# A change to a kernel

A Trainium2 kernel in Tile for eight cores. Each change is traced through the code before it is run; then its result is given, and at the end why.

## The inputs

From the reference program:

~~~python
kernel_name = 'mk_adaln_attn_ffn_d1_seqx_r8_fb44ea'
~~~

The reference program's inputs, by name, type and shape, before any split over the cores:

~~~text
x: bfloat16 [64, 32, 512]
cond_128: bfloat16 [64, 128]
fside_S_0: bfloat16 [32]
L0_cond_W0: bfloat16 [128, 128]
L0_cond_b0: bfloat16 [128]
L0_cond_W1: bfloat16 [128, 128]
L0_cond_b1: bfloat16 [128]
L0_cond_W2: bfloat16 [128, 8]
L0_cond_b2: bfloat16 [8]
L0_cond_weight: bfloat16 [8, 32, 32, 1]
L0_cond_bias_k: bfloat16 [8, 32]
L0_attn_Wq: bfloat16 [512, 512]
L0_attn_Wkv: bfloat16 [512, 32]
L0_attn_Wo: bfloat16 [512, 512]
L0_cond2_weight: bfloat16 [32, 8, 9]
L0_cond2_c_weight: bfloat16 [32, 128]
L0_ffn_W_org: bfloat16 [512, 512]
L0_ffn_lora_down: bfloat16 [8, 512, 64]
L0_ffn_lora_up: bfloat16 [8, 64, 512]
L0_ffn_lora_keys: bfloat16 [8, 128]
L0_ffn_Wq: bfloat16 [128, 512]
~~~

## The kernel

This version passes the check below.

~~~python
import ml_dtypes
import numpy as np
import concourse.bass as bass
from concourse import mybir
from concourse.libnrt import PhysicalAddress, logical_to_physical_core_id
from concourse.replica_groups import get_dma_mask_from_physical
BF = mybir.dt.bfloat16
FP = mybir.dt.float32
HF = mybir.dt.float16
ACTF = mybir.ActivationFunctionType
ALU = mybir.AluOpType
AX = mybir.AxisListType
ET = mybir.EngineType
def input_shard_spec():
    return {
        "x": (("core_a", "core_b", "hbm"), None, None),
        "cond_128": (("core_a", "core_b", "hbm"), None),
    }
def _const_tables():
    p = np.arange(128)
    a = np.zeros((128, 270), np.float32)
    a[:, 0:128] = np.eye(128)
    a[:, 128:132] = (p[:, None] // 32) == np.arange(4)[None, :]
    a[:, 132:136] = 0.25 * (((p[:, None] // 16) % 4) == np.arange(4)[None, :])
    a[:, 136:140] = ((p[:, None] % 32) // 8) == np.arange(4)[None, :]
    a[:, 140:142] = ((p[:, None] // 32) % 2) == np.arange(2)[None, :]
    a[:, 142:270] = (p[:, None] % 32) == (p[None, :] % 32)
    sel = np.zeros((8, 256), np.float32)
    for t in range(2):
        sel[:, 128 * t:128 + 128 * t] = np.arange(8)[:, None] == (4 * t + p[None, :] // 32)
    slopes = np.array([(2.0 ** (-0.25)) ** (i + 1) for i in range(32)], np.float32)
    q = np.arange(32)
    rel = (q[None, :] - q[:, None]).astype(np.float32)
    bias = slopes[None, :, None] * rel[:, None, :]
    bias = np.where((q[None, :] <= q[:, None])[:, None, :], bias, -1e30)
    hi = bias.astype(ml_dtypes.bfloat16)
    lo = np.where(bias > -1e29, bias - hi.astype(np.float32), 0.0)
    b = np.zeros((128, 512), np.float32)
    for j in range(2):
        hs = [8 * n + 4 * j + i for n in (0, 2, 1, 3) for i in range(4)]
        b[64 * j:64 * j + 32] = hi.astype(np.float32)[:, hs].reshape(32, 512)
        b[64 * j + 32:64 * j + 64] = lo[:, hs].reshape(32, 512)
    def split3(z):
        r = []
        for _ in range(3):
            w = z.astype(ml_dtypes.bfloat16).astype(np.float32)
            r.append(w)
            z = z - w
        return np.stack(r)
    c = np.zeros((70, 1152), np.float32)
    for gq in range(8):
        h = 8 * (0, 2, 1, 3)[gq % 4] + 4 * (gq // 4) + p // 32
        k = p % 32
        sl = slice(128 * gq, 128 * gq + 128)
        c[0:16, sl] = np.arange(16)[:, None] == (4 * (gq % 4) + p // 32)[None, :]
        c[32:64, sl] = q[:, None] == k[None, :]
        c[64:67, sl] = split3((slopes[h] * k).astype(np.float32))
        c[67:70, sl] = split3(-slopes[h])
    c[32:64, 1024:] = np.where(q[:, None] > (p % 32)[None, :], -1e30, 0.0)
    c[64:67, 1024:] = 1.0
    c[67:70, 1024:] = (p % 32)[None, :]
    return tuple(z.astype(ml_dtypes.bfloat16) for z in (a, b, sel, c))
def kernel(tc, ins, outs):
    nc = tc.nc
    v, s, g, t_, y_ = nc.vector, nc.scalar, nc.gpsimd, nc.tensor, nc.sync
    out = outs[0]
    ta, tb, ts, tl = _const_tables()
    ca_d = nc.inline_tensor(ta, name="const_a")
    cs_d = nc.inline_tensor(ts, name="const_s")
    cb_d = nc.inline_tensor(tb, name="const_b")
    cl_d = nc.inline_tensor(tl, name="const_l")
    with (
        tc.tile_pool(name="sb", bufs=1) as sb,
        tc.tile_pool(name="psum", bufs=1, space=bass.MemoryType.PSUM) as pp,
    ):
        def sbt(name, shape, dt=BF):
            return sb.tile(shape, dt, name=name, tag=name)
        def ps(t, shape=(128, 512), dt=FP):
            return pp.tile(list(shape), dt, name=f"w{t}", tag=f"w{t}", bufs=2)
        def ps2(t):
            return pp.tile([128, 512], FP, name=f"S{t}", tag=f"S{t}", bufs=2)
        def bc(ap, dim, n):
            a = ap.unsqueeze(dim)
            sh = list(a.shape)
            sh[dim] = n
            return a.broadcast_to(sh)
        recv = [[sbt(f"recv{k}{d}", [128, 4, 256]) for d in range(2)] for k in range(4)]
        osb = [sbt(f"osb{k}", [128, 256]) for k in range(4)]
        condT, cond = sbt("condT", [128, 8]), sbt("cond", [8, 128])
        W0, W1b, W2b = sbt("W0", [128, 128]), sbt("W1b", [128, 128]), sbt("W2b", [128, 8])
        W2, fs = sbt("W2", [128, 8], FP), sbt("fs", [32, 1])
        b0, b1, b2 = sbt("b0", [1, 128]), sbt("b1", [1, 128]), sbt("b2", [1, 8])
        ca, cb, csel = sbt("ca", [128, 270]), sbt("cb", [128, 512]), sbt("csel", [8, 256])
        cl = sbt("cl", [70, 1152])
        p32, p32c = sbt("p32", [32, 8, 33]), sbt("p32c", [32, 200])
        x = [sbt(f"x{t}", [128, 512]) for t in range(2)]
        Wq, Wkv, Wo = sbt("Wq", [128, 4, 512]), sbt("Wkv", [128, 4, 32]), sbt("Wo", [128, 4, 512])
        Worg, down, up = sbt("Worg", [128, 4, 512]), sbt("down", [128, 8, 4, 64]), sbt("up", [128, 4, 512])
        Wqf, keys = sbt("Wqf", [128, 512]), sbt("keys", [8, 128])
        ones = sbt("ones", [128, 128])
        xp = [sbt(f"xp{t}", [128, 520]) for t in range(2)]
        ysr = [sbt(f"ysr{t}", [128, 4, 4, 32]) for t in range(2)]
        xr = ins["x"].rearrange("(t b) s h -> t (b s) h", t=2)
        dum = sbt("dum", [128, 1], FP)
        v.memset(dum[:], 0.0)
        v.memset(ones[:], 1.0)
        s.activation(dum[:], dum[:], ACTF.Gelu)
        y_.dma_start(out=condT[:], in_=ins["cond_128"].rearrange("b d -> d b"))
        y_.dma_start(out=W0[:], in_=ins["L0_cond_W0"][:, :])
        y_.dma_start(out=b0[:], in_=ins["L0_cond_b0"][:].unsqueeze(0))
        y_.dma_start(out=W1b[:], in_=ins["L0_cond_W1"][:, :])
        y_.dma_start(out=b1[:], in_=ins["L0_cond_b1"][:].unsqueeze(0))
        y_.dma_start(out=p32[:, :, 0:32], in_=ins["L0_cond_weight"].rearrange("k o i one -> o k (i one)"))
        y_.dma_start(out=ca[:], in_=ca_d[:, :])
        y_.dma_start(out=x[0][:], in_=xr[0])
        y_.dma_start(out=Wkv[:], in_=ins["L0_attn_Wkv"].rearrange("(c p) n -> p c n", p=128))
        y_.dma_start(out=x[1][:], in_=xr[1])
        y_.dma_start(out=cb[:], in_=cb_d[:, :])
        y_.dma_start(out=Wq[:], in_=ins["L0_attn_Wq"].rearrange("(c p) n -> p c n", p=128))
        y_.dma_start(out=cl[:], in_=cl_d[:, :])
        y_.dma_start(out=Worg[:], in_=ins["L0_ffn_W_org"].rearrange("(c p) n -> p c n", p=128))
        wor = ins["L0_attn_Wo"].rearrange("(n m e) o -> n e m o", n=2, m=4)
        for n in range(2):
            y_.dma_start(out=Wo[64 * n:64 * n + 64], in_=wor[n])
        y_.dma_start(out=down[:].rearrange("p e c r -> p e (c r)"),
                     in_=ins["L0_ffn_lora_down"].rearrange("e (p c) r -> p e (c r)", c=4))
        y_.dma_start(out=Wqf[:], in_=ins["L0_ffn_Wq"][:, :])
        y_.dma_start(out=up[:], in_=ins["L0_ffn_lora_up"].rearrange("(ch e) r o -> (e r) ch o", e=2))
        g.dma_start(out=W2b[:], in_=ins["L0_cond_W2"][:, :])
        g.dma_start(out=p32[:, :, 32], in_=ins["L0_cond_bias_k"].rearrange("k o -> o k"))
        g.dma_start(out=b2[:], in_=ins["L0_cond_b2"][:].unsqueeze(0))
        g.dma_start(out=csel[:], in_=cs_d[:, :])
        g.dma_start(out=p32c[:, 0:72], in_=ins["L0_cond2_weight"].rearrange("o i t -> o (i t)"))
        g.dma_start(out=p32c[:, 72:200], in_=ins["L0_cond2_c_weight"][:, :])
        g.dma_start(out=fs[:], in_=ins["fside_S_0"][:].unsqueeze(1))
        g.dma_start(out=cond[:], in_=ins["cond_128"][:, :])
        ident = ca[:, 0:128]
        m4, m8, mg, m2 = ca[:, 128:132], ca[:, 132:136], ca[:, 136:140], ca[:, 140:142]
        ind = ca[:, 142:270]
        with (
            tc.collective(replica_groups=[list(range(8))], shared_outs=[r[:] for k in recv for r in k], sems=8) as cc,
            tc.manual_schedule(engines={ET.PE, ET.Activation, ET.DVE, ET.Pool}),
        ):
            warm = ps2(1)
            def spin(n):
                for _ in range(n):
                    t_.matmul(warm[:, 0:128], lhsT=ones[:], rhs=ones[:], start=True, stop=True)
            spin(20)
            p1 = ps(0)
            t_.matmul(p1[:, 0:8], lhsT=W0[:], rhs=condT[:], start=True, stop=False)
            t_.matmul(p1[:, 0:8], lhsT=b0[:], rhs=ones[0:1, 0:8], start=False, stop=True)
            h1, h1h, h1l = sbt("h1", [128, 8], FP), sbt("h1h", [128, 8]), sbt("h1l", [128, 8])
            s.activation(h1h[:], p1[:, 0:8], ACTF.Gelu)
            s.activation(h1[:], p1[:, 0:8], ACTF.Gelu)
            v.tensor_tensor(h1l[:], h1[:], h1h[:], ALU.subtract)
            spin(6)
            p2 = ps(1)
            t_.matmul(p2[:, 0:8], lhsT=b1[:], rhs=ones[0:1, 0:8], start=True, stop=False)
            t_.matmul(p2[:, 0:8], lhsT=W1b[:], rhs=h1h[:], start=False, stop=False)
            t_.matmul(p2[:, 0:8], lhsT=W1b[:], rhs=h1l[:], start=False, stop=True)
            h2 = sbt("h2", [128, 8], FP)
            s.activation(h2[:], p2[:, 0:8], ACTF.Gelu)
            s.activation(dum[:], p2[:, 0:1], ACTF.Exp, scale=0.0)
            v.tensor_copy(W2[:], W2b[:])
            spin(4)
            p3 = ps(0)
            t_.matmul(p3[0:8, 0:8], lhsT=h2[:], rhs=W2[:], start=True, stop=False)
            spin(3)
            t_.matmul(p3[0:8, 0:8], lhsT=ones[0:1, 0:8], rhs=b2[:], start=False, stop=True)
            spin(2)
            prep = ps(1)
            t_.matmul(prep[:, 0:264], lhsT=ind[0:32], rhs=p32[:].rearrange("p k i -> p (k i)"), start=True, stop=True)
            lm = sbt("lm", [8, 1], FP)
            v.tensor_reduce(lm[:], p3[0:8, 0:8], AX.X, ALU.max, negate=True)
            spin(5)
            att16, ls, lr16 = sbt("att16", [8, 8], HF), sbt("ls", [8, 1], FP), sbt("lr16", [8, 1], HF)
            s.activation(att16[:], p3[0:8, 0:8], ACTF.Exp, bias=lm[:], accum_out=ls[:])
            prm = sbt("prm", [128, 8, 33])
            v.tensor_copy(prm[:].rearrange("p k i -> p (k i)"), prep[:, 0:264])
            with nc.allow_low_precision("softmax denominators in fp16, like the weights they scale"):
                v.reciprocal(lr16[:], ls[:])
            patt = ps(0)
            for t in range(2):
                t_.matmul(patt[:, 8 * t:8 * t + 8], lhsT=csel[:, 128 * t:128 * t + 128], rhs=att16[:],
                          start=True, stop=True)
            plr = ps(1)
            for t in range(2):
                t_.matmul(plr[:, t:t + 1], lhsT=csel[:, 128 * t:128 * t + 128], rhs=lr16[:],
                          start=True, stop=True)
            spin(6)
            pm = ps(1)
            t_.matmul(pm[:, 0:200], lhsT=ind[0:32], rhs=p32c[:], start=True, stop=True)
            prm2 = sbt("prm2", [128, 200])
            s.copy(prm2[:], pm[:, 0:200])
            spin(10)
            aggT, dagb = [], []
            attc = sbt("attc", [128, 18], FP)
            lrs = attc[:, 16:18]
            E = sbt("convE", [128, 9, 4, 8])
            wv = prm2[:, 0:72].rearrange("p (i t) -> p t i", i=8)
            m4r = sbt("m4r", [128, 2, 4], FP)
            for t in range(2):
                tmp = sbt(f"aggtmp{t}", [128, 8, 33], FP)
                if t == 0:
                    v.tensor_tensor(tmp[:], prm[:], bc(patt[:, 0:8], 2, 33), ALU.mult)
                    v.tensor_copy(attc[:, 0:16], patt[:, 0:16])
                    v.tensor_copy(lrs, plr[:, 0:2])
                else:
                    g.tensor_tensor(tmp[:], prm[:], bc(attc[:, 8:16], 2, 33), ALU.mult)
                    g.tensor_tensor(E[:], bc(wv, 2, 4), bc(bc(mg, 1, 9), 3, 8), ALU.mult)
                agg = sbt(f"agg{t}", [128, 33], FP)
                v.tensor_reduce(agg[:], tmp[:].rearrange("p k i -> p i k"), AX.X, ALU.add)
                if t == 0:
                    v.tensor_tensor(m4r[:], bc(m4, 1, 2), bc(lrs, 2, 4), ALU.mult)
                agt = sbt(f"agt{t}", [128, 32], FP)
                v.transpose(agt[:], agg[:, 0:32])
                ags = sbt(f"ags{t}", [128, 1], FP)
                v.tensor_tensor(ags[:], agg[:, 32:33], lrs[:, t:t + 1], ALU.mult)
                ab = sbt(f"aggT{t}", [128, 4, 32], HF)
                v.tensor_tensor(ab[:], bc(agt[:], 1, 4), bc(m4r[:, t, :], 2, 32), ALU.mult)
                aggT.append(ab)
                db = sbt(f"dagb{t}", [128, 128], HF)
                s.activation(db[:], ident, ACTF.Copy, scale=ags[:])
                dagb.append(db)
            WkR = sbt("WkR", [128, 4, 128])
            for c in range(4):
                g.tensor_copy(WkR[:, c, :].rearrange("p (h d) -> p h d", h=8), bc(Wkv[:, c, 0:16], 1, 8))
            Rm = [[sbt(f"Rm{t}{j}", [70, 128]) for j in range(2)] for t in range(2)]
            Vb = [sbt(f"Vb{t}", [128, 4, 68]) for t in range(2)]
            ETr, Wc = sbt("convET", [128, 9, 32]), sbt("Wc", [128, 9, 66])
            wsum = sbt("wsum", [128, 9], FP)
            g.dma_start(out=keys[:], in_=ins["L0_ffn_lora_keys"][:, :])
            for t in range(2):
                g.tensor_copy(Vb[t][:, :, 64:68], bc(m4, 1, 4))
                g.memset(xp[t][:, 0:4], 0.0)
                g.memset(xp[t][:, 516:520], 0.0)
            for t in range(2):
                for j in range(2):
                    g.tensor_copy(Rm[t][j][:], cl[:, 1024:1152])
            S = [None, None]
            st = [dict(), dict()]
            def stage_sb(t):
                S[t] = [ps2(t), ps2(t)]
                for hf in range(2):
                    t_.matmul(S[t][hf][:], lhsT=ind[64 * hf:64 * hf + 64],
                              rhs=cb[64 * hf:64 * hf + 64], start=True, stop=True, skip_group_check=True)
            def stage_a(t):
                cT = sbt(f"cT{t}", [128, 4, 128], HF)
                for j in range(2):
                    pcT = ps(t)
                    for k in range(2):
                        c = 2 * j + k
                        t_.matmul(pcT[:, 128 * k:128 * k + 128], lhsT=x[t][:, c * 128:(c + 1) * 128],
                                  rhs=aggT[t][:].rearrange("p b o -> p (b o)"),
                                  start=(k == 0), stop=True, skip_group_check=True)
                    t_.matmul(pcT[:, 0:256].rearrange("p (c n) -> p c n", c=2), lhsT=ones[:], rhs=bc(dagb[t][:], 1, 2),
                              start=False, stop=True, skip_group_check=True)
                    (s.copy, v.tensor_copy)[j](cT[:, 2 * j:2 * j + 2].rearrange("p c n -> p (c n)"), pcT[:, 0:256])
                st[t]["cT"] = cT
            def stage_kv(t):
                cT = st[t]["cT"]
                pkv = (ps2, ps)[t](1)
                for c in range(4):
                    t_.matmul(pkv[:, 0:128], lhsT=WkR[:, c, :], rhs=cT[:, c, :],
                              start=(c == 0), stop=(c == 3))
                for c in range(4):
                    t_.matmul(pkv[:, 128:144], lhsT=cT[:, c, :], rhs=Wkv[:, c, 16:32], start=(c == 0), stop=(c == 3))
                Kb = sbt(f"Kb{t}", [128, 4, 4, 32], HF)
                Vp = sbt(f"Vp{t}", [128, 16], HF)
                Ve = sbt(f"Ve{t}", [128, 4, 16], HF)
                v.tensor_tensor(Kb[:], bc(pkv[:, 0:128].rearrange("p (b k) -> p b k", b=4), 2, 4),
                                bc(bc(m8, 1, 4), 3, 32), ALU.mult)
                v.tensor_copy(Vp[:], pkv[:, 128:144])
                g.tensor_tensor(Ve[:], bc(Vp[:], 1, 4), bc(m4, 2, 16), ALU.mult)
                st[t].update(Ve=Ve, Kb=Kb)
            def stage_q(t, j):
                cT = st[t]["cT"]
                if j == 0:
                    st[t]["qT"] = sbt(f"qT{t}", [128, 4, 128], HF)
                pq, qT = ps(t), st[t]["qT"]
                for i in range(2):
                    n = j + 2 * i
                    for c in range(4):
                        t_.matmul(pq[:, i * 128:(i + 1) * 128], lhsT=Wq[:, c, n * 128:(n + 1) * 128],
                                  rhs=cT[:, c, :], start=(c == 0), stop=(c == 3))
                s.copy(qT[:, 2 * j:2 * j + 2].rearrange("p c n -> p (c n)"), pq[:, 0:256])
            def stage_v():
                pv = ps(1)
                Vr = sbt("Vr", [128, 2, 4, 16], HF)
                for t in range(2):
                    t_.matmul(pv[:, 64 * t:64 * t + 64], lhsT=ind, rhs=st[t]["Ve"][:].rearrange("p b d -> p (b d)"),
                              start=True, stop=True)
                s.copy(Vr[:].rearrange("p t b d -> p (t b d)"), pv[:, 0:128])
                for t in range(2):
                    g.tensor_tensor(Vb[t][:, :, 0:64].rearrange("p b (h d) -> p b h d", h=4), bc(Vr[:, t], 2, 4),
                                    bc(bc(m4, 1, 4), 3, 16), ALU.mult)
            def stage_s(t):
                qT, Kb = st[t]["qT"], st[t]["Kb"]
                for n in range(4):
                    for hf in range(2):
                        for b in range(4):
                            t_.matmul(S[t][hf][32 * b:32 * b + 32, n * 128:n * 128 + 128],
                                      lhsT=qT[64 * hf:64 * hf + 64, n, 32 * b:32 * b + 32],
                                      rhs=Kb[64 * hf:64 * hf + 64, b].rearrange("p h k -> p (h k)"),
                                      start=False, stop=True, skip_group_check=True)
            def stage_stq(t):
                qT, Kb = st[t]["qT"], st[t]["Kb"]
                ST = [ps(t), ps(t)]
                for b in range(4):
                    for j in range(2):
                        t_.matmul(ST[j][:].rearrange("p (n q) -> p n q", n=4)[:, :, 32 * b:32 * b + 32],
                                  lhsT=Kb[64 * j:64 * j + 64, b].rearrange("p h k -> p (h k)"),
                                  rhs=qT[64 * j:64 * j + 64, :, 32 * b:32 * b + 32],
                                  start=(b == 0), stop=True, skip_group_check=True)
                st[t]["ST"] = ST
                st[t]["AT"] = [sbt(f"AT{t}{j}", [128, 4, 128]) for j in range(2)]
            def stage_max(t, j):
                mx = sbt(f"mx{t}{j}", [128, 16])
                s3 = S[t][j][:].rearrange("p (h k) -> p h k", h=16)
                with nc.allow_low_precision("row max rounded to bf16"):
                    v.tensor_reduce(mx[:], s3, AX.X, ALU.max, negate=True)
                st[t][f"mx{j}"] = mx
            def stage_mt(t, j):
                mx = st[t][f"mx{j}"]
                pm = S[t][j][:, 0:64].bitcast(BF)
                t_.transpose(pm[0:16, 0:128], mx[:], ident)
                s.copy(Rm[t][j][0:16, :], pm[0:16, 0:128])
            def stage_ep(t, j):
                ST = st[t]["ST"][j]
                for k in range(4):
                    gq = 4 * j + k
                    t_.matmul(ST[:, 128 * k:128 * k + 128], lhsT=cl[:, 128 * gq:128 * gq + 128], rhs=Rm[t][j][:],
                              start=False, stop=True, skip_group_check=True)
            def stage_ea(t, j):
                s.activation(st[t]["AT"][j][:].rearrange("p g n -> p (g n)"), st[t]["ST"][j][:], ACTF.Exp)
            def stage_av(t, j):
                AT = st[t]["AT"][j]
                if j == 0:
                    st[t]["pO"] = [None, None]
                    st[t]["oT"] = sbt(f"oT{t}", [128, 4, 128])
                pO = st[t]["pO"][j] = ps2(t)
                for k in range(4):
                    for b in range(4):
                        t_.matmul(pO[32 * b:32 * b + 32, 68 * k:68 * k + 68],
                                  lhsT=AT[:, k, 32 * b:32 * b + 32], rhs=Vb[t][:, b, :],
                                  start=True, stop=True, skip_group_check=True)
            def stage_n(t, j):
                po = st[t]["pO"][j][:, 0:272].rearrange("p (g n) -> p g n", g=4)
                rD = sbt(f"rD{t}{j}", [128, 4, 4], FP)
                v.reciprocal(rD[:], po[:, :, 64:68])
                on = sbt(f"on{t}{j}", [128, 256])
                v.tensor_tensor(on[:].rearrange("p (g h d) -> p g h d", g=4, h=4),
                                po[:, :, 0:64].rearrange("p g (h d) -> p g h d", h=4), bc(rD[:], 3, 16), ALU.mult)
                st[t][f"on{j}"] = on
            def stage_ot(t, j):
                on, oT = st[t][f"on{j}"], st[t]["oT"]
                pt = ps(1, (128, 1024), BF)
                for k in range(2):
                    t_.transpose(pt[:, 128 * k:128 * k + 128], on[:, 128 * k:128 * k + 128], ident)
                s.copy(oT[:, j::2], pt[:, 0:256].rearrange("p (c n) -> p c n", c=2))
            def stage_o(t):
                oT = st[t]["oT"]
                px = ps2(t)
                for c in (0, 2, 1, 3):
                    t_.matmul(px[:], lhsT=oT[:, c, :], rhs=Wo[:, c, :], start=(c == 0), stop=(c == 3))
                v.tensor_tensor(xp[t][:, 4:516], px[:], x[t][:], ALU.add)
            def stage_conv(t):
                yT = sbt(f"yT{t}", [128, 4, 128])
                py = [ps2(t), ps2(t)]
                for c in range(4):
                    for tt in range(-1, 9):
                        for r in range(2):
                            rs = slice(64 * r, 64 * r + 64)
                            o = py[r][:, 66 * c:66 * c + 66]
                            if tt < 0:
                                t_.matmul(o, lhsT=ones[rs, :], rhs=dctx[t][rs, :], start=True, stop=False)
                            else:
                                t_.matmul(o, lhsT=xp[t][rs, c + tt:c + tt + 509:4], rhs=Wc[rs, tt, :],
                                          start=False, stop=(tt == 8))
                for r in range(2):
                    pv = py[r][:, 0:264].rearrange("p (c n) -> p c n", c=4)
                    s.copy(ysr[t][:, :, 2 * r:2 * r + 2, 0], pv[:, :, 64:66])
                    s.copy(yT[:, :, 64 * r:64 * r + 64], pv[:, :, 0:64])
                st[t]["yT"] = yT
            def stage_pc(t):
                co = st[t]["co"]
                pC = ps(t)
                for c in range(4):
                    t_.matmul(pC[:, 4 * c:4 * c + 4], lhsT=co[:, 2 * c:2 * c + 2, :].rearrange("p e r -> p (e r)"),
                              rhs=ident[:, 0:128:32], start=True, stop=True)
                Cc = sbt(f"Cc{t}", [128, 16], FP)
                v.tensor_copy(Cc[:], pC[:, 0:16])
                st[t]["Cc"] = Cc
            def stage_router(t):
                pl = ps(t)
                for c in range(4):
                    t_.matmul(pl[:, 0:8], lhsT=ysr[t][:, c].rearrange("p b o -> p (b o)"), rhs=G[:, c, :],
                              start=(c == 0), stop=(c == 3))
                st[t]["pl"] = pl
            def stage_rs(t):
                pl = st[t]["pl"]
                rm = sbt(f"rm{t}", [128, 1], FP)
                v.tensor_reduce(rm[:], pl[:, 0:8], AX.X, ALU.max, negate=True)
                re = sbt(f"re{t}", [128, 8], FP)
                rsum = sbt(f"rsum{t}", [128, 1], FP)
                s.activation(re[:], pl[:, 0:8], ACTF.Exp, bias=rm[:], accum_out=rsum[:])
                rr = sbt(f"rr{t}", [128, 1], FP)
                v.reciprocal(rr[:], rsum[:])
                st[t].update(re=re, rr=rr)
            def stage_co(t):
                re, rr = st[t]["re"], st[t]["rr"]
                co = sbt(f"co{t}", [128, 8, 64])
                v.tensor_scalar(co[:], bc(re[:], 2, 64), rr[:], None, ALU.mult)
                st[t]["co"] = co
            def stage_h(t):
                yT = st[t]["yT"]
                ph = ps(t)
                for n in range(4):
                    for c in range(4):
                        t_.matmul(ph[:, n * 128:(n + 1) * 128],
                                  lhsT=downc[:, c, n * 128:(n + 1) * 128], rhs=yT[:, c, :],
                                  start=(c == 0), stop=(c == 3))
                st[t]["ph"] = ph
            def stage_hs(t):
                ph, Cc = st[t]["ph"], st[t]["Cc"]
                hs = sbt(f"hs{t}", [128, 4, 128])
                v.tensor_tensor(hs[:].rearrange("p c (b n) -> p (c b) n", b=4),
                                ph[:].rearrange("p (cb n) -> p cb n", n=32), bc(Cc[:], 2, 32), ALU.mult)
                st[t]["hs"] = hs
            def stage_base(t):
                yT = st[t]["yT"]
                po = [ps2(t), ps2(t)]
                for c in range(4):
                    for k in range(2):
                        t_.matmul(po[k][:, 0:256], lhsT=yT[:, c, :], rhs=WoT[:, c, 256 * k:256 * k + 256],
                                  start=(c == 0), stop=(c == 3))
                st[t]["po"] = po
            def stage_add(t, k):
                v.tensor_tensor(osb[2 * t + k][:], st[t]["po"][k][:, 0:256],
                                xp[t][:, 4 + 256 * k:260 + 256 * k], ALU.add)
            def stage_out(t):
                po, hs = st[t]["po"], st[t]["hs"]
                for k in range(2):
                    cs_ = slice(256 * k, 256 * k + 256)
                    for c in range(4):
                        t_.matmul(po[k][:, 0:256], lhsT=hs[:, c, :], rhs=up[:, c, cs_],
                                  start=False, stop=True, skip_group_check=True)
            def send(pieces, first):
                for arm in tc.SwitchCoreId([ET.Pool], n=128):
                    r = arm.logical % 8
                    root = logical_to_physical_core_id(arm.logical - r, arm.pa.node_id)
                    rpa = PhysicalAddress.from_phys(root)
                    for k in pieces:
                        if r != 0:
                            cc.remote_dma(recv[k][r // 4][:, r % 4], osb[k][:], pid=rpa.pnc, routing_id=rpa.rid,
                                          dma_engine_mask=get_dma_mask_from_physical(arm.pa.phys, root),
                                          remote_sem=cc.sems[2 * k + r // 4])
                        else:
                            if first and k == pieces[0]:
                                cc.wait_entry_barrier(synchronizes=[])
                            for d in range(2):
                                tot = sum(
                                    bin(get_dma_mask_from_physical(
                                        logical_to_physical_core_id(arm.logical + q, arm.pa.node_id),
                                        arm.pa.phys)).count("1")
                                    for q in range(4 * d + (d == 0), 4 * d + 4))
                                cc.wait_inc(cc.sems[2 * k + d], tot, acquire=[recv[k][d][:]])
            cj = [sbt(f"cj{t}", [128, 128], FP) for t in range(2)]
            dctx = [sbt(f"dctx{t}", [128, 66]) for t in range(2)]
            cs = [sbt(f"cs{t}", [128, 1], FP) for t in range(2)]
            def prep_conv_b():
                v.transpose(ETr[:].rearrange("p t o -> p (t o)"), E[:].rearrange("p t a b -> p (t a b)"))
            def prep_conv_c():
                v.tensor_reduce(wsum[:], ETr[:], AX.X, ALU.add)
                g.tensor_tensor(Wc[:, :, 0:64].rearrange("p t (b o) -> p t b o", b=2), bc(ETr[:], 2, 2),
                                bc(bc(m2, 1, 9), 3, 32), ALU.mult)
                g.tensor_tensor(Wc[:, :, 64:66], bc(wsum[:], 2, 2), bc(m2, 1, 9), ALU.mult)
            def prep_ctx_a():
                pr = ps2(1)
                crep = sbt("crep", [128, 257])
                t_.matmul(pr[:, 256:257], lhsT=ind[0:32], rhs=fs[:], start=True, stop=True)
                for t in range(2):
                    t_.matmul(pr[:, 128 * t:128 * t + 128], lhsT=csel[:, 128 * t:128 * t + 128], rhs=cond[:],
                              start=True, stop=True)
                s.copy(crep[:], pr[:, 0:257])
                st[0]["fb"] = crep[:, 256:257]
                for t in range(2):
                    g.tensor_tensor(cj[t][:], crep[:, 128 * t:128 * t + 128], prm2[:, 72:200], ALU.mult)
            def prep_ctx(t):
                v.tensor_reduce(cs[t][:], cj[t][:], AX.X, ALU.add)
            def prep_dctx(t):
                g.tensor_tensor(cs[t][:], cs[t][:], st[0]["fb"], ALU.add)
                for r in range(2):
                    rs = slice(64 * r, 64 * r + 64)
                    g.tensor_scalar(dctx[t][rs, 0:64], ident[rs, rs], cs[t][rs], None, ALU.mult)
                g.tensor_scalar(dctx[t][:, 64:66], m2, cs[t][:], None, ALU.mult)
            G = sbt("G", [128, 4, 8])
            def prep_router(t):
                pk = ps(t)
                t_.matmul(pk[:, 0:8], lhsT=keys[:], rhs=ident[0:8, 0:8], start=True, stop=True)
                kT = sbt("kT", [128, 8])
                s.copy(kT[:], pk[:, 0:8])
                for c in range(4):
                    t_.matmul(pk[:, 64 + 8 * c:72 + 8 * c], lhsT=Wqf[:, c::4], rhs=kT[:], start=True, stop=True)
                s.activation(G[:].rearrange("p c e -> p (c e)"), pk[:, 64:96], ACTF.Copy,
                             scale=float(1.0 / (32.0 * np.sqrt(128.0))))
            WoT = sbt("WoT", [128, 4, 512])
            downc = sbt("downc", [128, 4, 512])
            def prep_wot_t(k):
                pw = st[0][f"pw{k}"] = ps(0, (128, 1024), BF)
                for i in range(2):
                    for oc in range(4):
                        t_.transpose(pw[:, i * 512 + oc * 128:i * 512 + (oc + 1) * 128], Worg[:, oc, 2 * k + i::4], ident)
            def prep_wot_e(k, i, eng):
                eng(WoT[:, 2 * k + i, :], st[0][f"pw{k}"][:, 512 * i:512 * i + 512])
            stage_a(0)
            stage_sb(0)
            prep_conv_b()
            stage_a(1)
            stage_kv(0)
            prep_conv_c()
            stage_q(0, 0)
            stage_q(0, 1)
            stage_kv(1)
            for t in range(2):
                g.memset(ysr[t][:], 0.0)
            stage_q(1, 0)
            stage_s(0)
            stage_q(1, 1)
            stage_max(0, 0)
            stage_max(0, 1)
            prep_ctx_a()
            stage_v()
            stage_sb(1)
            stage_mt(0, 0)
            stage_stq(0)
            stage_s(1)
            stage_mt(0, 1)
            stage_ep(0, 0)
            stage_max(1, 0)
            stage_max(1, 1)
            stage_ea(0, 0)
            stage_ep(0, 1)
            stage_stq(1)
            stage_mt(1, 0)
            stage_ea(0, 1)
            stage_ep(1, 0)
            stage_av(0, 0)
            stage_mt(1, 1)
            prep_wot_t(0)
            stage_ea(1, 0)
            stage_ep(1, 1)
            stage_n(0, 0)
            stage_av(0, 1)
            prep_wot_t(1)
            stage_ea(1, 1)
            stage_n(0, 1)
            stage_ot(0, 0)
            stage_av(1, 0)
            stage_n(1, 0)
            stage_ot(0, 1)
            stage_av(1, 1)
            stage_n(1, 1)
            for t in range(2):
                prep_ctx(t)
            prep_dctx(0)
            stage_o(0)
            stage_ot(1, 0)
            stage_ot(1, 1)
            for c in range(4):
                g.tensor_copy(downc[:, c, :].rearrange("p (e r) -> p e r", e=8), down[:, :, c, :])
            prep_dctx(1)
            prep_wot_e(0, 0, s.copy)
            prep_wot_e(0, 1, s.copy)
            stage_o(1)
            prep_wot_e(1, 0, s.copy)
            prep_wot_e(1, 1, s.copy)
            stage_conv(0)
            prep_router(0)
            stage_conv(1)
            stage_router(0)
            stage_rs(0)
            stage_co(0)
            stage_h(0)
            stage_pc(0)
            stage_base(0)
            stage_hs(0)
            stage_router(1)
            stage_rs(1)
            stage_out(0)
            stage_add(0, 0)
            stage_co(1)
            stage_add(0, 1)
            send([0, 1], True)
            stage_h(1)
            stage_pc(1)
            stage_base(1)
            stage_hs(1)
            stage_out(1)
            stage_add(1, 0)
            stage_add(1, 1)
            send([2, 3], False)
        o4 = out.rearrange("(r t b) s h -> t (b s) r h", r=8, t=2)
        for arm in tc.SwitchCoreId([ET.SP], n=128):
            if arm.logical % 8 == 0:
                for k in range(4):
                    t, lo_ = k // 2, 256 * (k % 2)
                    hi_ = lo_ + 256
                    y_.dma_start(out=o4[t][:, 0, lo_:hi_], in_=osb[k][:])
                    y_.dma_start(out=o4[t][:, 1:4, lo_:hi_], in_=recv[k][0][:, 1:4])
                    y_.dma_start(out=o4[t][:, 4:8, lo_:hi_], in_=recv[k][1][:])
~~~

## The check

Each version is built for the chip and then run in the instruction-level simulator with its race detector on. The run must end, and the outputs must be finite and agree with the reference within bounds. A version can fail by a data race, a semaphore race, a deadlock, NaN or inf, wrong values, a read of memory that it has not written, or a refusal by the build. The simulator fills memory that was never written with NaN and refuses most reads of bytes that still belong to an earlier tile. Tile gives a tile its slot at its first write; tiles of one tag take their slots in the order in which the code first writes them, while other ready work may be reordered; a deadlock over slots is found when the kernel is built.

## Change 1, to the kernel above

~~~diff
--- before.py
+++ after.py
@@ -192,7 +192,7 @@
             t_.matmul(pm[:, 0:200], lhsT=ind[0:32], rhs=p32c[:], start=True, stop=True)
             prm2 = sbt("prm2", [128, 200])
             s.copy(prm2[:], pm[:, 0:200])
-            spin(10)
+            spin(8)
             aggT, dagb = [], []
             attc = sbt("attc", [128, 18], FP)
             lrs = attc[:, 16:18]
@@ -259,7 +259,7 @@
                 st[t]["cT"] = cT
             def stage_kv(t):
                 cT = st[t]["cT"]
-                pkv = (ps2, ps)[t](1)
+                pkv = ps2(1)
                 for c in range(4):
                     t_.matmul(pkv[:, 0:128], lhsT=WkR[:, c, :], rhs=cT[:, c, :],
                               start=(c == 0), stop=(c == 3))
@@ -324,7 +324,7 @@
                 mx = st[t][f"mx{j}"]
                 pm = S[t][j][:, 0:64].bitcast(BF)
                 t_.transpose(pm[0:16, 0:128], mx[:], ident)
-                s.copy(Rm[t][j][0:16, :], pm[0:16, 0:128])
+                (s.copy, v.tensor_copy)[t](Rm[t][j][0:16, :], pm[0:16, 0:128])
             def stage_ep(t, j):
                 ST = st[t]["ST"][j]
                 for k in range(4):
@@ -364,10 +364,11 @@
                 for c in (0, 2, 1, 3):
                     t_.matmul(px[:], lhsT=oT[:, c, :], rhs=Wo[:, c, :], start=(c == 0), stop=(c == 3))
                 v.tensor_tensor(xp[t][:, 4:516], px[:], x[t][:], ALU.add)
-            def stage_conv(t):
-                yT = sbt(f"yT{t}", [128, 4, 128])
-                py = [ps2(t), ps2(t)]
-                for c in range(4):
+            def stage_conv(t, cs_):
+                if cs_[0] == 0:
+                    st[t].update(yT=sbt(f"yT{t}", [128, 4, 128]), py=[ps2(t), ps2(t)])
+                yT, py = st[t]["yT"], st[t]["py"]
+                for c in cs_:
                     for tt in range(-1, 9):
                         for r in range(2):
                             rs = slice(64 * r, 64 * r + 64)
@@ -377,11 +378,10 @@
                             else:
                                 t_.matmul(o, lhsT=xp[t][rs, c + tt:c + tt + 509:4], rhs=Wc[rs, tt, :],
                                           start=False, stop=(tt == 8))
-                for r in range(2):
+                for r in range(2 if cs_[-1] == 3 else 0):
                     pv = py[r][:, 0:264].rearrange("p (c n) -> p c n", c=4)
                     s.copy(ysr[t][:, :, 2 * r:2 * r + 2, 0], pv[:, :, 64:66])
                     s.copy(yT[:, :, 64 * r:64 * r + 64], pv[:, :, 0:64])
-                st[t]["yT"] = yT
             def stage_pc(t):
                 co = st[t]["co"]
                 pC = ps(t)
@@ -472,6 +472,7 @@
                 v.transpose(ETr[:].rearrange("p t o -> p (t o)"), E[:].rearrange("p t a b -> p (t a b)"))
             def prep_conv_c():
                 v.tensor_reduce(wsum[:], ETr[:], AX.X, ALU.add)
+            def prep_conv_d():
                 g.tensor_tensor(Wc[:, :, 0:64].rearrange("p t (b o) -> p t b o", b=2), bc(ETr[:], 2, 2),
                                 bc(bc(m2, 1, 9), 3, 32), ALU.mult)
                 g.tensor_tensor(Wc[:, :, 64:66], bc(wsum[:], 2, 2), bc(m2, 1, 9), ALU.mult)
@@ -495,22 +496,25 @@
                     g.tensor_scalar(dctx[t][rs, 0:64], ident[rs, rs], cs[t][rs], None, ALU.mult)
                 g.tensor_scalar(dctx[t][:, 64:66], m2, cs[t][:], None, ALU.mult)
             G = sbt("G", [128, 4, 8])
-            def prep_router(t):
-                pk = ps(t)
+            kT = sbt("kT", [128, 8])
+            def prep_router_a():
+                pk = ps(1)
                 t_.matmul(pk[:, 0:8], lhsT=keys[:], rhs=ident[0:8, 0:8], start=True, stop=True)
-                kT = sbt("kT", [128, 8])
                 s.copy(kT[:], pk[:, 0:8])
+            def prep_router_b():
+                pk = ps(1)
                 for c in range(4):
-                    t_.matmul(pk[:, 64 + 8 * c:72 + 8 * c], lhsT=Wqf[:, c::4], rhs=kT[:], start=True, stop=True)
-                s.activation(G[:].rearrange("p c e -> p (c e)"), pk[:, 64:96], ACTF.Copy,
+                    t_.matmul(pk[:, 8 * c:8 * c + 8], lhsT=Wqf[:, c::4], rhs=kT[:], start=True, stop=True)
+                s.activation(G[:].rearrange("p c e -> p (c e)"), pk[:, 0:32], ACTF.Copy,
                              scale=float(1.0 / (32.0 * np.sqrt(128.0))))
             WoT = sbt("WoT", [128, 4, 512])
             downc = sbt("downc", [128, 4, 512])
-            def prep_wot_t(k):
-                pw = st[0][f"pw{k}"] = ps(0, (128, 1024), BF)
-                for i in range(2):
-                    for oc in range(4):
-                        t_.transpose(pw[:, i * 512 + oc * 128:i * 512 + (oc + 1) * 128], Worg[:, oc, 2 * k + i::4], ident)
+            def prep_wot_t(k, i):
+                if i == 0:
+                    st[0][f"pw{k}"] = ps(0, (128, 1024), BF)
+                pw = st[0][f"pw{k}"]
+                for oc in range(4):
+                    t_.transpose(pw[:, i * 512 + oc * 128:i * 512 + (oc + 1) * 128], Worg[:, oc, 2 * k + i::4], ident)
             def prep_wot_e(k, i, eng):
                 eng(WoT[:, 2 * k + i, :], st[0][f"pw{k}"][:, 512 * i:512 * i + 512])
             stage_a(0)
@@ -521,75 +525,80 @@
             prep_conv_c()
             stage_q(0, 0)
             stage_q(0, 1)
+            prep_ctx_a()
             stage_kv(1)
-            for t in range(2):
-                g.memset(ysr[t][:], 0.0)
             stage_q(1, 0)
             stage_s(0)
+            stage_stq(0)
             stage_q(1, 1)
+            prep_conv_d()
+            for t in range(2):
+                g.memset(ysr[t][:], 0.0)
+            stage_v()
             stage_max(0, 0)
             stage_max(0, 1)
-            prep_ctx_a()
-            stage_v()
             stage_sb(1)
+            stage_s(1)
             stage_mt(0, 0)
-            stage_stq(0)
-            stage_s(1)
+            stage_max(1, 0)
+            stage_max(1, 1)
+            for t in range(2):
+                prep_ctx(t)
             stage_mt(0, 1)
             stage_ep(0, 0)
-            stage_max(1, 0)
-            stage_max(1, 1)
             stage_ea(0, 0)
             stage_ep(0, 1)
+            stage_ea(0, 1)
             stage_stq(1)
             stage_mt(1, 0)
-            stage_ea(0, 1)
+            stage_mt(1, 1)
+            stage_av(0, 0)
             stage_ep(1, 0)
-            stage_av(0, 0)
-            stage_mt(1, 1)
-            prep_wot_t(0)
             stage_ea(1, 0)
             stage_ep(1, 1)
+            stage_ea(1, 1)
             stage_n(0, 0)
             stage_av(0, 1)
-            prep_wot_t(1)
-            stage_ea(1, 1)
+            prep_wot_t(0, 0)
             stage_n(0, 1)
+            stage_av(1, 0)
+            prep_wot_t(0, 1)
             stage_ot(0, 0)
-            stage_av(1, 0)
             stage_n(1, 0)
+            stage_av(1, 1)
+            prep_wot_t(1, 0)
             stage_ot(0, 1)
-            stage_av(1, 1)
             stage_n(1, 1)
-            for t in range(2):
-                prep_ctx(t)
-            prep_dctx(0)
+            prep_wot_t(1, 1)
+            stage_ot(1, 0)
             stage_o(0)
-            stage_ot(1, 0)
             stage_ot(1, 1)
+            prep_router_a()
+            for t in range(2):
+                prep_dctx(t)
             for c in range(4):
                 g.tensor_copy(downc[:, c, :].rearrange("p (e r) -> p e r", e=8), down[:, :, c, :])
-            prep_dctx(1)
             prep_wot_e(0, 0, s.copy)
+            stage_o(1)
+            prep_router_b()
             prep_wot_e(0, 1, s.copy)
-            stage_o(1)
             prep_wot_e(1, 0, s.copy)
+            stage_conv(0, (0, 1, 2, 3))
             prep_wot_e(1, 1, s.copy)
-            stage_conv(0)
-            prep_router(0)
-            stage_conv(1)
+            stage_conv(1, (0, 1))
             stage_router(0)
             stage_rs(0)
             stage_co(0)
+            stage_conv(1, (2, 3))
             stage_h(0)
             stage_pc(0)
+            stage_router(1)
             stage_base(0)
             stage_hs(0)
-            stage_router(1)
             stage_rs(1)
+            stage_co(1)
             stage_out(0)
             stage_add(0, 0)
-            stage_co(1)
             stage_add(0, 1)
             send([0, 1], True)
             stage_h(1)
~~~

### Trace

**Step 1. The hunks in order.**
- `spin(8)`: two fewer warm matmuls into `warm` (tag S1).
- `stage_kv`: `pkv = ps2(1)` for both t. The t=1 tile leaves tag w1 for tag S1.
- `stage_mt`: for t=1 the copy into `Rm[1][j]` moves from ACT to DVE.
- `stage_conv(t, cs_)`: `yT` and `py` are made when `cs_[0] == 0`; the copies run when `cs_[-1] == 3`.
- `prep_conv_c` splits off `prep_conv_d`, the Pool writes of `Wc`.
- `prep_router` splits into a and b, each with its own w1 tile; the product moves to columns 0:32; `kT` is made outside.
- `prep_wot_t(k, i)`: half of the transposes per call.
- The call list is reordered.

**Step 2. Tag S1, two slots.** PE keeps program order, so a deadlock needs a tile whose first write precedes, in the code, an accessor of the tile two places earlier in its tag. In first-write order:
1. `warm`
2. `pkv0`
3. `pr`
4. `pkv1`
5. `S[1][0]`
6. `S[1][1]`
7. `pO(1,0)`
8. `pO(1,1)`
9. `px1`
10. `py1[0]`
11. `py1[1]`
12. `po1[0]`
13. `po1[1]`

- 3 needs 1: the last `spin` is `spin(8)`, before every stage.
- 4 needs 2: `Kb0` and `Vp0` are read off `pkv0` inside `stage_kv(0)`.
- 5 needs 3: `s.copy(crep[:], pr[:, 0:257])` sits in `prep_ctx_a`, now before `stage_kv(1)`.
- 6 needs 4: the `Kb1` and `Vp1` reads precede `stage_sb(1)`.
- 7 and 8 need 5 and 6: the last accessors are the DVE copies of `stage_mt(1,0)` and `(1,1)`, both before `stage_av(1,0)`.
- 9 needs 7: `stage_n(1,0)` precedes `stage_o(1)`.
- 10 and 11 need 8 and 9: `stage_n(1,1)` and the `xp[1]` add precede `stage_conv(1, (0, 1))`.
- 12 and 13 need 10 and 11: the copies after `(2, 3)` precede `stage_base(1)`.

No wait points forward here.

**Step 3. Tag S0.** The order is `S[0][0]`, `S[0][1]`, `pO(0,0)`, `pO(0,1)`, `px0`, `py0` twice, `po0` twice. `stage_av(0,0)` needs `stage_max(0,0)` and `stage_mt(0,0)` with its copy; both come earlier. `px0` needs `stage_n(0,0)`. `py0` needs `stage_n(0,1)` and the `xp[0]` add. `po0` needs the copies that end `stage_conv(0, (0, 1, 2, 3))`. All are earlier in the code.

**Step 4. Tag w0, where the long-lived `pw` tiles sit.** After the setup tiles `p1`, `p3`, `patt` the order is two `pcT`, two `pq`, two `ST[0]`, `pw0`, `pw1`, `pl0`, `ph0`, `pC0`.
- `ST[0]` needs the two `qT0` copies, done before `stage_stq(0)`.
- `pw0` and `pw1` need `stage_ea(0,0)` and `(0,1)`, both before `prep_wot_t(0, 0)`.
- From `prep_wot_t(1, 0)` both slots are held until `prep_wot_e`. Does anything take w0 in between? `stage_ot` uses `ps(1, ...)`, the router parts use `ps(1)`, and the o and conv stages use `ps2`. Nothing does.
- `pl0` needs `pw0` free: `prep_wot_e(0, 1, s.copy)` precedes `stage_router(0)`. `ph0` needs `pw1` free: `prep_wot_e(1, 1, s.copy)` precedes it too. `pC0` needs `stage_rs(0)`, earlier.

**Step 5. Tag w1.** After `p2`, `prep`, `plr`, `pm`: two `pcT1`, `pq(1,0)`, `pq(1,1)`, `pv`, two `ST[1]`, four `pt`, two `pk`, `pl1`, `ph1`, `pC1`.
- `pv` needs the `pq(1,0)` copy. The `ST[1]` pair needs the `pq(1,1)` copy and the `Vr` copy; both precede `stage_stq(1)`.
- The first two `pt` need `stage_ea(1,0)` and `(1,1)`, which stand before `stage_ot(0, 0)`.
- `pk` a needs the copy of `stage_ot(1,0)`; `pk` b needs that of `stage_ot(1,1)`. `pl1` and `ph1` need the `kT` copy and the `G` activation. `pC1` needs `stage_rs(1)`, before `stage_pc(1)`.

No cycle appears in any tag, and across engines each consumer follows its producer in the code.

**Step 6. Moved reads: is each operand written earlier?**
- `prep_ctx_a` reads `prm2`, `csel`, `cond`, `fs`: written in setup.
- `prep_ctx` reads `cj`, written in `prep_ctx_a`. `prep_dctx` reads `cs` and `fb` and runs for both t before `stage_conv(0, ...)`.
- `prep_conv_d` reads `ETr` and `wsum`, written by `prep_conv_b` and `prep_conv_c`; `Wc` is complete long before conv.
- The `ysr` memsets precede the conv copies.
- `stage_stq(0)` reads both `qT0` halves and `Kb0`; `stage_s(1)` reads `qT1`, finished by `stage_q(1, 1)` above it.
- `stage_v` follows both `stage_kv` calls.
- Each `stage_ep(t,j)` follows its `stage_mt(t,j)`, and each `stage_av(t,j)` its `stage_ea(t,j)`.
- `stage_o(0)` follows `stage_ot(0,0)` and `(0,1)`; `stage_o(1)` follows `stage_ot(1,1)`.
- `stage_base(0)` needs all of `WoT`, whose last part is `prep_wot_e(1, 1, s.copy)`, earlier. `stage_pc(1)` needs `co1`, written by the earlier `stage_co(1)`.

**Step 7. Does splitting conv break an accumulation group?** For c=0 the columns are 0:66, for c=1 66:132, for c=3 198:264. Each c runs tt = -1 with `start=True` and ends at tt = 8, in bank `py[r]`. The split falls between c=1 and c=2, when both groups are complete. The Trainium skill's PSUM page says that `first_mm` clears written-bits over the bank, not data, so c=2's start leaves columns 0:132 intact, and nobody adds to them again. Router matmuls in between write `pl0`, another bank. With `(0, 1)` the copy loop is `range(0)`; with `(2, 3)` it is `range(2)` on the stored tiles. Row halves r keep separate banks.

**Step 8. Do other open accumulations survive the reorder?** `S[1]` is seeded by `stage_sb(1)` and added to by `stage_s(1)`, adjacent calls. `S[0]` is seeded early; S0's other slot is `S[0][1]`, and its next tiles come only after `stage_mt(0,*)`. The transposes of `stage_mt(1,*)`, which clear bits, follow `stage_max(1,*)`, the last reader of the scores. `ST[0]` stays open from `stage_stq(0)` to `stage_ep(0,*)`; the matmuls between write w1, S1 and S0 banks. `pkv1` has two successive closed groups in one bank. `po0` stays open from `stage_base(0)` to `stage_out(0)` with no other S0 tile between.

**Step 9. Operand legality.** `v.tensor_copy` reads PSUM as bf16 and writes `Rm` in SBUF: the PSUM page allows VectorE reads of any dtype at element alignment. `pm[0:16, ...]` and `Rm[0:16]` both start at partition 0. The full-tile Pool write of `Rm` comes earlier, and Tile orders the overlap. `pk[:, 0:32]` holds four 8-column products, each a single closed matmul, and the activation reads exactly 0:32. Pool still touches no PSUM, since `cj` reads `crep`.

**Step 10. Sends and values.** `send`, its semaphores and `osb` are unchanged, and `stage_add(0,*)` still precedes `send([0, 1], True)`. The arithmetic is the same, with one copy on another engine. The spin result is never read.

**Step 11. Weighing.** No fault emerged. The riskiest new access is the first write of `pkv1` and then `S[1]` into the crowded S1 slots; it is closed by the `crep` copy in `prep_ctx_a` now standing before `stage_kv(1)` and `stage_sb(1)`. The forecast is a pass.

Verdict before the run: it passes the check (chance of passing: 92 in 100).

### Result

The version passed the check.

## Why change 1 passed

A near version deadlocked:

~~~text
concourse.bass_interp.DeadlockException: Deadlock detected!
Tile S1_538 (needed by I-540, InstMatmult from kernel.py::482) is waiting for a slot of tag 'S1' (without tag= or offset=, a tile's tag is its name) of pool 'psum' (bufs=2); all of that tag's slots are held by S1_500, S1_501.
If the tiles on a line above must be live at the same time, raise bufs= for their tag or give some of them another tag.
Core 0, ins I-541, InstMatmult from kernel.py::484 deadlocked waiting for instruction I-540, InstMatmult from kernel.py::482 to start in instruction I-541
[cut]
~~~

From that version to this one:

~~~diff
--- before.py
+++ after.py
@@ -526,4 +526,5 @@
             stage_q(0, 0)
             stage_q(0, 1)
+            prep_ctx_a()
             stage_kv(1)
             stage_q(1, 0)
@@ -540,5 +541,4 @@
             stage_s(1)
             stage_mt(0, 0)
-            prep_ctx_a()
             stage_max(1, 0)
             stage_max(1, 1)
~~~

The tight place is tag `S1` (bufs=2). In this version `prep_ctx_a()` stands before `stage_kv(1)`, so its tile `pr` is written third and freed by `s.copy(crep[:], pr[:, 0:257])`. `pkv1` follows, and `stage_sb(1)` then fills both slots with `S[1][0]` and `S[1][1]`, which stay held until the `stage_max(1, j)` reads and the `stage_mt(1, j)` transposes and copies.

The near version calls `prep_ctx_a()` after `stage_sb(1)`, `stage_s(1)` and `stage_mt(0, 0)`. `pr` then asks for a third slot. The message matches: S1_538, needed by the matmul I-540, waits while S1_500 and S1_501 hold the tag. Counted from the diff's hunk headers, line 482 is the first matmul of `prep_ctx_a` and line 484 its second, so S1_538 is `pr`. S1_500 and S1_501 are then the two `S[1]` tiles, the last two of the tag that are written before it. The transposes of `stage_mt(1, j)` come later on PE, behind the blocked matmul, so the slots never free. I-541, waiting for I-540 to start, shows that queue.

The rule is in the message: both slots held, `pr` not given one. That PE's instructions keep their order in the code comes here from `tc.manual_schedule`, which lists `ET.PE`.

On a chip. No chip run of this version is shown, and a pass in the simulator leaves that open.

The trace in hindsight. The forecast was right, and for the right cause. Step 2 decided it: it listed the S1 tiles in first-write order and closed "5 needs 3" with the `crep` copy, part of the call whose move makes the near version stall; Step 11 named the same copy. The result settles the open doubt over crowded S1 slots. No step rests on left-out lines. No second fault was named.

To carry over. When a call that takes a tile of a two-slot tag is moved across code that holds both slots, list that tag's tiles in first-write order and check that the last accessor of the tile two places back comes earlier in the code than the new tile's first write.
